# A change to a kernel

A Trainium2 kernel in raw Bass. Each change is traced through the code before it is run; then its result is given, and at the end why.

## The inputs

From the reference program:

~~~python
kernel_name = 'mk_prb_d1_jaxref_r4_0d889c'
_drawn_inputs = setup_inputs
def setup_inputs(seed: int=0):
    np.random.seed(seed)
    _w = jnp.asarray
    def _L0_attn_setup():
        import jax, jax.numpy as jnp
        import numpy as np
        B, S, E, H = (2, 512, 512, 16)
        NOPE, ROPE, VD = (128, 64, 128)
        QH = NOPE + ROPE
        LORA = 128
        ROPE_THETA = 10000.0
        EPS = 1e-06
        def _rope(xp, cos, sin):
            d2 = xp.shape[-1] // 2
            x1, x2 = (xp[..., :d2], xp[..., d2:])
            return jnp.concatenate([x1 * cos - x2 * sin, x2 * cos + x1 * sin], axis=-1)
        key = jax.random.key(seed)
        ks = jax.random.split(key, 5)
        sd = lambda n: 1.0 / np.sqrt(n)
        return {'x': jax.random.normal(ks[0], (B, S, E), jnp.float32), 'wq': jax.random.normal(ks[1], (E, H * QH), jnp.float32) * sd(E), 'wkv_a': jax.random.normal(ks[2], (E, LORA + ROPE), jnp.float32) * sd(E), 'wkv_b': jax.random.normal(ks[3], (LORA, H * (NOPE + VD)), jnp.float32) * sd(LORA), 'wo': jax.random.normal(ks[4], (H * VD, E), jnp.float32) * sd(H * VD), 'kv_norm_scale': jnp.ones((LORA,), jnp.float32)}
    _L0_attn_in = _L0_attn_setup()
    def _L0_ffn_setup():
        import math
        import jax, jax.numpy as jnp
        import numpy as np
        DIM = 512
        RANK = 8
        B, T = (4, 1024)
        def _orthogonal(key, n):
            a = jax.random.normal(key, (n, n), dtype=jnp.float32)
            q, r = jnp.linalg.qr(a)
            q = q * jnp.sign(jnp.diagonal(r))[None, :]
            return q
        key = jax.random.key(seed)
        kx, kf = jax.random.split(key)
        x = jax.random.normal(kx, (B, T, DIM), dtype=jnp.float32)
        fkeys = jax.random.split(kf, RANK)
        factors = jnp.stack([_orthogonal(fkeys[r], DIM) * (r + 1) ** (-0.5) for r in range(RANK)])
        bias = jnp.zeros((DIM,), dtype=jnp.float32)
        return {'x': x, 'factors': factors, 'bias': bias}
    _L0_ffn_in = _L0_ffn_setup()
    _d = {'L0_attn_x': _L0_attn_in['x'], 'L0_attn_wq': _L0_attn_in['wq'], 'L0_attn_wkv_a': _L0_attn_in['wkv_a'], 'L0_attn_wkv_b': _L0_attn_in['wkv_b'], 'L0_attn_wo': _L0_attn_in['wo'], 'L0_attn_kv_norm_scale': _L0_attn_in['kv_norm_scale'], 'L0_ffn_factors': _L0_ffn_in['factors'], 'L0_ffn_bias': _L0_ffn_in['bias']}
    _x0 = _d['L0_attn_x']
    _d['L0_attn_x'] = jax.random.normal(jax.random.fold_in(jax.random.key(seed), 1), (1, 2048, 512), dtype=_x0.dtype)
    del _x0
    return _d
def setup_inputs(seed=0):
    import zlib
    import numpy as np
    out = dict(_drawn_inputs(seed))
    spreads = {'L0_attn_kv_norm_scale': (1.0, 0.2), 'L0_ffn_bias': (0.0, 0.1)}
    factors = {}
    for name, (base, spread) in spreads.items():
        noise = np.random.default_rng([zlib.crc32(name.encode()), seed]).standard_normal(out[name].shape)
        drawn = base * np.exp(spread * noise) if base else spread * noise
        out[name] = jnp.asarray(drawn.astype(out[name].dtype))
    for name, factor in factors.items():
        out[name] = (out[name] * factor).astype(out[name].dtype)
    return out
~~~

## The kernel

This version passes the check below. Parts that the changes do not touch are left out, as marked.

~~~python
from contextlib import ExitStack
import numpy as np
import concourse.bass as bass
from concourse import mybir
F32, F32R = mybir.dt.float32, mybir.dt.float32r
F16, BF16 = mybir.dt.float16, mybir.dt.bfloat16
ALU = mybir.AluOpType
ACT = mybir.ActivationFunctionType
AX_X = mybir.AxisListType.X
P = 128
S, E, H = 2048, 512, 16
NOPE, ROPE, VD, LORA, RANK = 128, 64, 128, 128, 8
QH, HALF = NOPE + ROPE, ROPE // 2
CH = 512
NT, NC, KE, QT = S // P, S // CH, E // P, CH // P
NP = NT // 2
SCALE = QH ** -0.5
NEG = -1.0e30
XS, VS, KS, WS, PS, BACK = 2.0 ** 10, 2.0 ** 12, 2.0 ** 8, 2.0 ** 15, 2.0 ** 15, 2.0 ** -14
RS = XS * WS * BACK
HEADROOM = float(np.log(PS))
TINY = 1.0e-30
ROOT, FOURTH = float(0x5F3759DF), float(0x2FA00000)
I32 = mybir.dt.int32
NF = RANK * KE
ORDER = (3, 2, 1, 0)
NU = NC * H
FFN = tuple(range(NT // 2, NT)) + tuple(range(QT, 2 * QT)) + tuple(range(QT))
SBANKS, OB, MB = 4, 4, 5
MBANKS = 3
NEX, NST = 4, 8
def chunk(i):
    return ORDER[i // H]
def pieces(c, r):
    w = [CH] * c + [(r + 1) * P]
    if c and r == 0:
        w[c - 1:] = [CH - P, 2 * P]
    return [(sum(w[:p]), n) for p, n in enumerate(w)]
FIRST = [sum(QT * (chunk(m) + 1) for m in range(i)) for i in range(NU + 1)]
PIECES = FIRST[NU]
def piece(i, r, p):
    return FIRST[i] + r * (chunk(i) + 1) + p
def shrink(c):
    return 2.0 ** -(24 + (0, 1, 2, 2)[c])
def rows_done(R):
    i, r = divmod(R, QT)
    return piece(i, r, chunk(i)) + 1
def pe_at(e):
    return (e - 1, 0) if e % H == 0 else (e - 2, 3)
def value_tiles(i, r):
    if not 1 <= i <= NU:
        return range(0)
    n = QT * (chunk(i - 1) + 1)
    c = chunk(i) if i < NU else 0
    cuts = (0, 0, 0, 0, n) if c == 0 else (0, 0, 0, n // 2, n) if c == 1 else (0, 0, n // 3, 2 * n // 3, n)
    return range(cuts[r], cuts[r + 1])
def fills(i, r):
    out = []
    if r == 0:
        if i + 1 < NU:
            out.append(("q", i + 1))
        if 1 <= i <= H:
            out.append(("nv", i - 1))
        if i and i % 2 == 0 and i + 2 < H:
            out.append(("nrm", i + 2))
    if i == NU - 1:
        out += [("out", (i - 2) * QT + t) for t in range(QT) if r == 3]
    elif 2 <= i:
        out.append(("out", (i - 2) * QT + r))
    if r == 0:
        if i % 2 and i + 2 < H:
            out.append(("tq", i + 2))
        if i == 0:
            out += [("sqk", 2), ("sqf", 0)]
        if i // H == NC - 1 and i + 1 < NU and (i + 1) % H:
            out.append(("parts", i + 1))
    if i == 0 and r >= 2:
        out += [("ffn", n) for n in range((r - 2) * QT, (r - 1) * QT)]
    for k in range(2, NC):
        if i == k * H + 4:
            out.append(("ffn", k * QT + r))
    if r == 1:
        if i == 0:
            out.append(("nrm", 2))
        if i % 2 == 0 and i + 2 < H:
            out.append(("wpe", i + 2))
        if i == 0:
            out.append(("nf", 0))
        if i % 2 == 0 and i + 2 < H:
            out.append(("tq", i + 2))
        if i + 2 <= H + 2:
            out.append(("tkv", i + 2))
        if 1 <= i <= H:
            out += [("wo", i - 1), ("wo_low", i - 1)]
        if H <= i <= NU:
            out.append(("den", i - 1))
        if i // H < NC - 1 and i + 1 < NU and (i + 1) % H:
            out.append(("parts", i + 1))
        if i % 2 and i + 3 < H:
            out += [("sk", i + 3), ("sqp", i + 3)]
    if r == 2 and i % 2 == 0 and i + 2 < H:
        out.append(("wpe_low", i + 2))
    for e in range(2, NU, 2):
        if (i, r) == pe_at(e):
            out.append(("pe", e))
    if value_tiles(i, r):
        out.append(("pv", (i - 1, value_tiles(i, r))))
    if r == 2:
        if 1 <= i <= H:
            out.append(("wvo", i - 1))
        if i + 2 < H:
            out.append(("wabs", i + 2))
        if i + 1 < NU and (i + 1) % H == 0:
            out.append(("parts", i + 1))
        if i % 2 and i + 3 < H:
            out += [("sq0", i + 3), ("sqk", i + 3)]
        if 4 <= i + 3 <= H + 2:
            out.append(("sv", i + 3))
    if r == 3:
        if 1 <= i < H:
            out.append(("den", i - 1))
        if i < H:
            out += [("sqv", i), ("sqo", i)]
        if i % 2 and i + 3 < H:
            out.append(("sq1", i + 3))
    if i == 0:
        out += [("bias", n) for n in range(2 * QT) if min((n + 1) // 3, 2) == r]
    for k in range(2, NC):
        if i == k * H + 1:
            out.append(("bias", k * QT + r))
    return out
IN_BANKS = ("q", "pe", "tkv", "wvo", "tq", "wabs", "out", "ffn", "nf")
SOON = {"nv": 0, "nrm": 1, "out": 2, "tq": 3, "q": 4}
def bank_order():
    pre = []
    for t in range(NT + 4):
        if t < NT:
            pre.append(("xt", t))
        if t == 0:
            pre.append(("na", 0))
        if t == 7:
            pre.append(("nrm", 0))
        if t in (8, 11):
            pre += [("tq", t // 3 - 2), ("tkv", t // 3 - 2)]
        if t in (10, 13):
            pre.append(("wabs", t // 3 - 3))
        if t % 2 == 1 and 0 <= t // 2 - 2 < NP:
            pre.append(("kT", t // 2 - 2))
        if t == NT + 1:
            pre.append(("pe", 0))
        if t == NT + 2:
            pre.append(("q", 0))
    body = [k for i in range(NU + 2) for r in range(QT) for k in fills(i, r) if k[0] in IN_BANKS]
    return pre, body
def build(nc, x, wq, wkv_a, wkv_b, wo, kvs, factors, bias, rope_t, rope_n, out):
    ctx = ExitStack()
    with ctx:
        def sb(name, shape, dt):
            return ctx.enter_context(nc.sbuf_tensor(name, shape, dt))
        kTh = sb("kTh", [P, S], F16)
        kTl = sb("kTl", [P, S], F16)
        kRh = sb("kRh", [P, S], F16)
        kRl = sb("kRl", [P, S], F16)
        vH = sb("vH", [P, NT, LORA], F16)
        vL = sb("vL", [P, NT, LORA], F16)
        xT = sb("xT", [P, 2, KE, CH], F16)
        acc = sb("acc", [P, 2, QT, E], F32)
        st = sb("st", [P, NST, QT, 2, P], F16)
        ex = sb("ex", [P, NEX, CH], F32)
        wA = sb("wA", [P, 2, 2, E], F16)
        wP = sb("wP", [P, 2, E], F16)
        wa = sb("wa", [P, 2, KE, QH], F16)
        wX = sb("wX", [P, 2, E], F16)
        wKV = sb("wKV", [P, 2, 2 * P], F16)
        wsq = sb("wsq", [P, 2, KE, P], F32)
        wso = sb("wso", [P, E], F32)
        wsp = sb("wsp", [P, KE, P], F32)
        wsk = sb("wsk", [P, 4, P], F32)
        wsv = sb("wsv", [P, 2, P], F32)
        sqr = sb("sqr", [P, KE * CH], BF16)
        sqs = sb("sqs", [P, E + P], BF16)
        nrm = sb("nrm", [P, 4], F32)
        rows = sb("rows", [P, 2], F32)
        nra = sb("nra", [P, 1], F32)
        nrf = sb("nrf", [P, 1], F32)
        lat = sb("lat", [P, 5], F32)
        fsc = sb("fsc", [P, 4], F32)
        tot = sb("tot", [P, H // 2, 8], F32)
        scales = sb("scales", [P, H // 2, 5], F32)
        nv = sb("nv", [P, 2], F32)
        vtot = sb("vtot", [P, H, 6], F32)
        vsc = sb("vsc", [P, H, 3], F32)
        rtmp = sb("rtmp", [P, 2, QT], F32)
        ones = sb("ones", [P, P], F32)
        tiny = sb("tiny", [P, 1], F32)
        tab = sb("tab", [P, 2, CH], F32)
        rot = sb("rot", [P, 2, CH], F32)
        junk = sb("junk", [P, CH], BF16)
        gm = sb("gm", [P, 4, NC], F32)
        rm = sb("rm", [P, 4], F32)
        nm = sb("nm", [P, 4], F32)
        ssum = sb("ssum", [P, 2, QT, NC], F32)
        tsum = sb("tsum", [P, 2, QT], F32)
        rden = sb("rden", [P, 2, QT], F32)
        ident = sb("ident", [P, P], F32)
        cmask = sb("cmask", [P, CH], BF16)
        eps = sb("eps", [P, 3], F32)
        scl = sb("scl", [P, 2], F32)
        head = sb("head", [P, 1], F32)
        stats = sb("stats", [P, NT, 6], F32)
        mv = sb("mv", [P, NT, 2], F32)
        rstd = sb("rstd", [P, 3, NT], F32)
        ssq = sb("ssq", [P, 3, NT], F32)
        ps = ctx.enter_context(nc.psum_tensor("ps", [P, 8, CH], F32))
        q = sb("q", [P, 2, 3, CH], F16)
        with ExitStack() as stage_one:
            bias_sb = stage_one.enter_context(nc.sbuf_tensor("bias_all", [P, E], F32))
            ropen = stage_one.enter_context(nc.sbuf_tensor("ropen", [P, NT, 3, HALF], F32))
            kt_sb = stage_one.enter_context(nc.sbuf_tensor("kt", [P, 2, 2, 2 * P], F32))
            biasb = bias_sb[:, :]
            kt = [kt_sb[:, n, :, :] for n in range(2)]
        wV = sb("wV", [P, 2, 2, E], F16)
        oT = sb("oT", [P, 2, CH], F16)
        gap = sb("gap", [P, 3 * E], F32)
        with nc.sbuf_tensor("early", [P, 2, 4, 2, KE, CH], F16) as region:
# ... lines 226 to 236 left out
        wA_d = nc.dram_tensor("w_abs", [H, P, 2, E], F16).ap()
        wV_d = nc.dram_tensor("w_vo", [H, P, 2, E], F16).ap()
        wP_d = nc.dram_tensor("w_pe", [H // 2, P, 2, E], F16).ap()
        xT_d = nc.dram_tensor("x_t", [NC - 1, P, 2 * KE, CH], F16).ap()
        ff_d = nc.dram_tensor("f_sum", [P, 2 * KE, CH], F16).ap()
# ... lines 242 to 257 left out
        z = {n: ctx.enter_context(nc.semaphore("s_" + n)) for n in names}
        pre_uses, body_uses = bank_order()
        NPRE = len(pre_uses)
        uses = pre_uses + body_uses
        use = {k: n for n, k in enumerate(uses)}
        bank_of = [[MB, MB + 1, MB + 2, OB][n % 4] if n < NPRE else MB + (n - NPRE) % MBANKS
                   for n in range(len(uses))]
        def f(ap):
            return ap.bitcast(F32)
        def bank(key):
            return ps[:, bank_of[use[key]], :]
        def norm_sums(kind, n):
            if (kind, n) in use:
                return bank((kind, n))[:, 0:4]
            return ps[:, OB, 0:4] if kind == "nrm" else ps[:, OB, 4:6]
        def by4(ap):
            return ap.rearrange("p (k n) -> p k n", k=KE)
        def latent_bank(p2):
            return ps[:, p2 % 2, 0:2 * QH].rearrange("p (t n) -> p t n", t=2)
        def x_part(c, hl):
            return (xT if c == ORDER[0] else early[c])[:, hl, :, :]
        def x_tile(t, hl):
            return x_part(t // QT, hl)[:, :, (t % QT) * P:(t % QT + 1) * P]
        def x_in(t):
            c = t // QT
            if c in ORDER[:2]:
                return acc[:, ORDER.index(c), t % QT, :]
            return acc_st[:, c, t % QT, :]
        def residual(t):
            return acc[:, ORDER.index(t // QT) % 2, t % QT, :]
        def s_bank(n):
            return ps[:, n % SBANKS, :]
        def stage(n, keys):
            return st[:, n % NST, 0:keys // P, :, :]
        def landed(n):
            return z[f"d_pT{n % NST}"], 16 * (n // NST + 1)
        def pair(i):
            return i % H // 2
        def kv_cols(m):
            return slice(0 if m < H else P, 2 * P if m >= 3 else P)
        block = ctx.enter_context(nc.Block())
        @block.tensor
        def _(e):
            def three(o, a, b, first=True, last=True):
                e.matmul(o, a[0], b[0], start=first, stop=False)
                e.matmul(o, a[0], b[1], start=False, stop=False)
                return e.matmul(o, a[1], b[0], start=False, stop=last)
            def count(key):
                return key[1] // 2 + 1 if key[0] in ("pe", "nrm") else key[1] + 1
            def free_bank(key):
                n = use[key]
                before = [m for m in range(max(0, n - 8), n) if bank_of[m] == bank_of[n]]
                if before:
                    e.wait_ge(z["v_" + uses[before[-1]][0]], count(uses[before[-1]]))
                return bank(key)
            def outputs_bank_left():
                last = [k for k, b in zip(pre_uses, bank_of) if b == OB][-1]
                e.wait_ge(z["v_" + last[0]], count(last))
            def wq_transpose(h):
                b = free_bank(("tq", h))
                e.wait_ge(z[f"d_wq{h % 2}"], 16 * (h // 2 + 1))
                for k4 in range(KE):
                    ins = e.transpose(b[:, k4 * P:(k4 + 1) * P], wsq[:, h % 2, k4, :], ident[:, :])
                ins.then_inc(z["p_tq"], 1)
            def kv_transpose(m):
# ... lines 323 to 329 left out
                ins.then_inc(z["p_tkv"], 1)
            def norm(key, ready, columns):
                if key in use:
                    free_bank(key)
                elif key == ("nrm", 2):
                    outputs_bank_left()
                elif key == ("nv", 0):
                    e.wait_ge(z["v_nrm"], 2)
                elif key[0] == "nv":
                    e.wait_ge(z["v_o"], key[1])
                for name in ready:
                    e.wait_ge(z[name], count(key))
                e.matmul(norm_sums(*key)[:, 0:columns.shape[-1]], ones[:, :], columns, start=True, stop=True).then_inc(
                    z["p_" + key[0]], 1)
            def w_abs(h):
                b = free_bank(("wabs", h))
                e.wait_ge(z["v_tq"], h + 1)
                e.wait_ge(z["v_tkv"], h + 1)
                for k4 in range(KE):
                    cols = slice(k4 * P, (k4 + 1) * P)
                    ins = three(b[:, cols], [wX[:, a, cols] for a in range(2)], [wKV[:, a, 0:P] for a in range(2)])
                ins.then_inc(z["p_wabs"], 1)
            def w_vo(h):
                b = free_bank(("wvo", h))
                e.wait_ge(z["v_wo"], h + 1)
                e.wait_ge(z["v_tkv"], h + 4)
                three(b, [wKV[:, a, P:2 * P] for a in range(2)], [wV[:, h % 2, a, :] for a in range(2)]).then_inc(
                    z["p_wvo"], 1)
            def transpose_x(t):
                b = free_bank(("xt", t))
                e.wait_ge(z["a_xn"], t + 1)
                for k4 in range(KE):
                    ins = e.transpose(b[:, k4 * P:(k4 + 1) * P], xn[:, t % 2, k4 * P:(k4 + 1) * P], ident[:, :])
                ins.then_inc(z["p_xt"], 1)
# ... lines 364 to 383 left out
            def ffn(n):
# ... lines 385 to 390 left out
                for k4 in range(KE):
                    x4 = [(x_tile(t, a) if n < 2 * QT else xT[:, a, :, (t % QT) * P:(t % QT + 1) * P])[:, k4, :]
                          for a in range(2)]
                    ins = three(b, x4, [ff[:, a, k4, :] for a in range(2)], k4 == 0, k4 == KE - 1)
                ins.then_inc(z["p_ffn"], 1)
            def q_latent(i):
                b = free_bank(("q", i))
                if i < H:
                    e.wait_ge(z["v_wabs"], i + 1)
                else:
                    e.wait_ge(z[f"d_lA{i % 2}"], 16 * ((i - H) // 2 + 1))
                    if i % H == 0:
# ... lines 403 to 407 left out
            def q_rope(i):
                b = free_bank(("pe", i))
                if i < H:
                    e.wait_ge(z["v_wpe"], i // 2 + 1)
                else:
                    e.wait_ge(z["d_lP"], 16 * ((i - H) // 2 + 1))
                for k4 in range(KE):
# ... lines 415 to 457 left out
            def head_output(n):
# ... lines 459 to 461 left out
                if i < H:
                    e.wait_ge(z["v_wvo"], i + 1)
                else:
                    e.wait_ge(z[f"d_lV{i % 2}"], 16 * ((i - H) // 2 + 1))
                three(b, [oT[:, a, t * P:(t + 1) * P] for a in range(2)],
                      [wV[:, i % 2, a, :] for a in range(2)]).then_inc(z["p_out"], 1)
            def fill(kind, n):
                if kind == "q":
                    q_latent(n)
                elif kind == "pe":
                    q_rope(n)
                elif kind == "pv":
                    values(*n)
                elif kind == "out":
                    head_output(n)
                elif kind == "wvo":
                    w_vo(n)
                elif kind == "tq":
                    wq_transpose(n)
                elif kind == "tkv":
                    kv_transpose(n)
                elif kind == "wabs":
                    w_abs(n)
                elif kind == "ffn":
                    ffn(n)
                elif kind == "nrm":
                    norm((kind, n), ("a_sqp", "a_sq0", "a_sq1", "a_r8"), nrm[:, :])
                elif kind == "nf":
                    norm((kind, n), ("a_sqf",), nrf[:, :])
                elif kind == "nv":
                    norm((kind, n), ("a_sqv", "a_sqo"), nv[:, :])
            e.wait_ge(z["g_const"], 1)
            for t in range(NT + 4):
# ... lines 495 to 499 left out
                if t == 7:
                    norm(("nrm", 0), ("a_sqp", "a_sq0", "a_sq1", "a_r8"), nrm[:, :])
                if t in (8, 11):
                    wq_transpose(t // 3 - 2)
# ... lines 504 to 514 left out
            for i in range(NU + 2):
                for r in range(QT):
                    if i < NU:
                        for p in range(chunk(i) + 1):
                            scores(i, r, p)
                    for kind, n in fills(i, r):
                        fill(kind, n)
        @block.scalar
        def _(e):
            def normalize(t):
                e.wait_ge(z["v_nmr"], t // 2 + 1)
                if t >= 2:
                    e.wait_ge(z["p_xt"], t - 1)
                e.activation(xn[:, t % 2, :], x_in(t), ACT.Identity, bias=rstd[:, 2, t:t + 1],
                             scale=rstd[:, 1, t:t + 1]).then_inc(z["a_xn"], 1)
            def norm_scale(p2):
                ts = slice(2 * p2, 2 * p2 + 2)
                e.wait_ge(z["v_var"], p2 + 1)
                e.activation(rstd[:, 0, ts], mv[:, ts, 1], ACT.Sqrt, bias=eps[:, 0:1],
                             scale=XS ** -2).then_inc(z["a_sd"], 1)
# ... lines 535 to 557 left out
            def value_parts(p2):
                ts = slice(2 * p2, 2 * p2 + 2)
                e.wait_ge(z["a_kk"], p2 + 1)
                e.activation(vH[:, ts, :], kt[p2 % 2][:, :, 0:LORA], ACT.Copy).then_inc(z["a_vH"], 1)
            def keys(p2):
                b = bank(("kT", p2))
                cols = slice(2 * p2 * P, (2 * p2 + 2) * P)
                e.wait_ge(z["p_kT"], p2 + 1)
                e.activation(kTh[:, cols], b[:, 0:2 * P], ACT.Copy, scale=KS / VS)
                e.activation(kRh[:, cols], b[:, 2 * P:4 * P], ACT.Copy).then_inc(z["a_kT"], 1)
            def transpose_x(t):
                e.wait_ge(z["p_xt"], t + 1)
                e.activation(x_tile(t, 0), by4(bank(("xt", t))), ACT.Copy).then_inc(z["a_xt"], 1)
            def square_sum(w, at, total):
                return e.activation(sqr[:, at:at + w.shape[-1]], w, ACT.Square, accum_out=total)
            def squares(kind, i):
                w, at, total, load, loads = {
                    "sqp": (wsp[:, :, :].rearrange("p k n -> p (k n)"), 0, nrm[:, 2:3], "d_wp", 64),
                    "sq0": (wsq[:, 0, :, :].rearrange("p k n -> p (k n)"), E, nrm[:, 0:1], "d_wq0", 16),
                    "sq1": (wsq[:, 1, :, :].rearrange("p k n -> p (k n)"), 2 * E, nrm[:, 1:2], "d_wq1", 16),
                    "sqk": (wsk[:, i % 4:i % 4 + 2, :].rearrange("p a n -> p (a n)"), 3 * E, rows[:, 0:1], "g_sk", 1)}[kind]
                e.wait_ge(z[load], loads * (i // 2 + 1))
# ... lines 580 to 585 left out
                if kind == "sqk":
# ... lines 587 to 590 left out
                    e.wait_ge(z["a_r4"], i // 2 + 1)
                    e.activation(nrm[:, 3:4], rows[:, 1:2], ACT.Square).then_inc(z["a_r8"], 1)
            def factor_squares():
                e.wait_ge(z["g_fac"], NF - KE)
                for kind in ("sqp", "sq0", "sq1", "sqk"):
                    e.wait_ge(z["a_" + kind], 2)
                square_sum(fsum.rearrange("p k n -> p (k n)"), 0, nrf[:, :]).then_inc(z["a_sqf"], 1)
            def w_pe(i):
                e.wait_ge(z["v_tau"], i // 2 + 1)
                if i:
                    e.wait_ge(z["p_pe"], i // 2)
                    e.wait_ge(z["d_sP"], 16 * (i // 2))
                e.activation(by4(wP[:, 0, :]), wsp[:, :, :], ACT.Identity, bias=eps[:, 2:3],
                             scale=scales[:, i // 2, 4:5]).then_inc(z["a_wpe"], 1)
# ... lines 605 to 612 left out
            def value_squares(kind, h):
# ... lines 614 to 616 left out
                if h:
                    e.wait_ge(z["p_nv"], h)
                    e.wait_ge(z["a_" + kind], h)
                at0 = 0 if kind == "sqv" else 1
                e.activation(sqs[:, at:at + n], w, ACT.Square, accum_out=nv[:, at0:at0 + 1]).then_inc(
                    z["a_" + kind], 1)
            def q_latent(i):
                e.wait_ge(z["p_q"], i + 1)
                e.activation(q[:, i % 2, 0, :], bank(("q", i)), ACT.Copy, scale=BACK).then_inc(z["a_q"], 1)
            def rope_parts(i):
                e.wait_ge(z["g_rot"], i // 2 + 1)
                if i >= 2:
                    e.wait_ge(z["p_s"], FIRST[i - 1])
                e.activation(q[:, i % 2, 2, :], rot[:, 0, :], ACT.Copy).then_inc(z["a_parts"], 1)
            def exps(i, r, p):
                n = piece(i, r, p)
                k0, keys = pieces(chunk(i), r)[p]
                if p == 0:
                    e.wait_ge(z["v_nm"], i * QT + r + 1)
                    if r == 0 and i >= 2:
                        e.wait_ge(z["v_den"], i - 1)
                if n >= NEX:
                    e.wait_ge(z["g_pL"], n - NEX + 1)
                e.activation(ex[:, n % NEX, 0:keys], s_bank(n)[:, 0:keys], ACT.Exp,
                             bias=nm[:, (i * QT + r) % 4:(i * QT + r) % 4 + 1], scale=scales[:, pair(i), 2:3],
                             accum_out=ssum[:, i % 2, r, p:p + 1]).then_inc(z["a_exp"], 1)
            def high_parts(i, r, p):
                n = piece(i, r, p)
                k0, keys = pieces(chunk(i), r)[p]
                if n >= NST:
                    e.wait_ge(*landed(n - NST))
                e.wait_ge(z["a_exp"], n + 1)
                e.activation(stage(n, keys)[:, :, 0, :], ex[:, n % NEX, 0:keys].rearrange("p (t n) -> p t n", n=P),
                             ACT.Copy).then_inc(z["a_pH"], 1)
            def read_output(i):
                e.wait_ge(z["p_pv"], i + 1)
                if i:
                    e.wait_ge(z["p_out"], i * QT)
                e.activation(oT[:, 0, :], ps[:, OB, :], ACT.Copy, scale=shrink(chunk(i))).then_inc(z["a_o"], 1)
            def fill(kind, n):
                if kind == "q":
                    q_latent(n)
                elif kind == "parts":
                    rope_parts(n)
                elif kind == "pv":
                    if n[1].stop == QT * (chunk(n[0]) + 1):
                        read_output(n[0])
                elif kind == "wo":
                    w_o(n)
                elif kind == "wpe":
                    w_pe(n)
                elif kind == "nf":
                    factors_high()
                elif kind in ("sqp", "sq0", "sq1", "sqk"):
                    squares(kind, n)
                elif kind in ("sqo", "sqv"):
                    value_squares(kind, n)
                elif kind == "sqf":
                    factor_squares()
            def factors_high():
                e.wait_ge(z["v_fsc"], 1)
                e.activation(ff[:, 0, :, :], fsum, ACT.Identity, bias=eps[:, 2:3], scale=fsc[:, 1:2]).then_inc(
                    z["a_ff"], 1)
            e.wait_ge(z["g_zero"], 1)
            e.activation(ssq[:, 0, 0:1], eps[:, 0:1], ACT.Sqrt, bias=eps[:, 0:1])
            e.wait_ge(z["g_const"], 1)
            norm_scale(0)
            normalize(0)
            norm_scale(1)
            e.wait_ge(z["d_wa"], 16)
            square_sum(wa_f.rearrange("p k n -> p (k n)"), 0, nra[:, :]).then_inc(z["a_sqa"], 1)
            for t in range(NT + 4):
                p = t // 2
                if t + 1 < NT:
                    normalize(t + 1)
                if t < NT:
                    transpose_x(t)
                if t == 0:
                    e.wait_ge(z["v_lat"], 1)
                    e.activation(wa[:, 0, :, :], wa_f, ACT.Identity, bias=eps[:, 2:3], scale=lat[:, 0:1]).then_inc(
                        z["a_wa"], 1)
                if t % 2 == 0 and 0 <= p - 2 < NP:
                    latent_scale(p - 2)
                    value_parts(p - 2)
                if t == 3:
                    e.wait_ge(z["a_sqa"], 1)
                    squares("sqk", 0)
                    squares("sq0", 0)
                if t == 5:
                    squares("sq1", 0)
                    squares("sqp", 0)
                if t == 12:
                    w_pe(0)
                if t == NT:
                    squares("sq0", 2)
                    squares("sq1", 2)
                if t == NT + 1:
                    squares("sqp", 2)
                if t == NT + 3:
                    q_latent(0)
                if t % 2 == 1 and 0 <= p - 2 < NP:
                    keys(p - 2)
                if t % 2 == 1 and 0 <= p - 1 < NP:
                    latent(p - 1)
                if t % 2 == 1 and p + 2 < NP:
                    norm_scale(p + 2)
            rope_parts(0)
            for i in range(NU + 2):
                for r in range(QT):
                    last = chunk(i) if i < NU else -1
                    for p in range(last + 1):
                        exps(i, r, p)
                        if p:
                            high_parts(i, r, p - 1)
                        if p == 2 and r < 2:
                            for kind, n in fills(i, r):
                                if kind in ("q", "wo", "parts", "sqv"):
                                    fill(kind, n)
                    if last >= 0:
                        high_parts(i, r, last)
                    for kind, n in fills(i, r):
                        if last < 2 or r >= 2 or kind not in ("q", "wo", "parts", "sqv"):
                            fill(kind, n)
        @block.vector
        def _(e):
            def norm_stats(p2):
                e.wait_ge(z[f"d_x{p2 % 2}"], 16 * (p2 // 2 + 1))
                for t in range(2 * p2, 2 * p2 + 2):
                    ins = e.bn_stats(stats[:, t, :], x_in(t))
                ins.then_inc(z["v_bn"], 1)
                e.wait_ge(z["v_bn"], p2 + 1)
                for t in range(2 * p2, 2 * p2 + 2):
                    ins = e.bn_aggr(mv[:, t, :], stats[:, t, :])
                ins.then_inc(z["v_var"], 1)
            def norm_scale(p2):
                ts = slice(2 * p2, 2 * p2 + 2)
                e.wait_ge(z["a_sd"], p2 + 1)
                e.reciprocal(rstd[:, 1, ts], rstd[:, 0, ts]).then_inc(z["v_rstd"], 1)
                e.wait_ge(z["v_rstd"], p2 + 1)
                e.scalar_tensor_tensor(out=rstd[:, 2, ts], in0=mv[:, ts, 0], scalar=-1.0, in1=rstd[:, 1, ts],
                                       op0=ALU.mult, op1=ALU.mult).then_inc(z["v_nmr"], 1)
            def root(y, n):
                return e.tensor_scalar(y.bitcast(I32), n.bitcast(I32), -0.5, ROOT, ALU.mult, ALU.add)
            def fourth_root(y, n):
                return e.tensor_scalar(y.bitcast(I32), n.bitcast(I32), 0.25, FOURTH, ALU.mult, ALU.add)
            def scale_pair(i):
                t, sc = tot[:, i // 2, :], scales[:, i // 2, :]
                b = norm_sums("nrm", i)
                e.wait_ge(z["p_nrm"], i // 2 + 1)
                e.tensor_reduce(t[:, 0:1], b[:, 0:3], AX_X, ALU.add)
                e.tensor_tensor(t[:, 1:2], b[:, 3:4], tiny[:, :], ALU.max).then_inc(z["v_nrm"], 1)
                e.wait_ge(z["v_nrm"], i // 2 + 1)
                fourth_root(t[:, 2:3], t[:, 1:2]).then_inc(z["v_fourth"], 1)
                e.wait_ge(z["v_fourth"], i // 2 + 1)
                e.tensor_tensor(t[:, 1:2], t[:, 2:3], lat[:, 4:5], ALU.add).then_inc(z["v_prod"], 1)
                e.wait_ge(z["v_prod"], i // 2 + 1)
                root(t[:, 3:5], t[:, 0:2]).then_inc(z["v_root"], 1)
                e.wait_ge(z["v_root"], i // 2 + 1)
                e.tensor_tensor(t[:, 5:6], t[:, 3:4], t[:, 4:5], ALU.mult)
                e.tensor_scalar(sc[:, 0:2], t[:, 3:5], WS, None, ALU.mult).then_inc(z["v_w2"], 1)
                e.wait_ge(z["v_w2"], i // 2 + 1)
                e.reciprocal(t[:, 6:7], t[:, 5:6]).then_inc(z["v_inv"], 1)
                e.scalar_tensor_tensor(out=sc[:, 4:5], in0=t[:, 5:6], scalar=WS * KS / RS, in1=lat[:, 2:3],
                                       op0=ALU.mult, op1=ALU.mult).then_inc(z["v_tau"], 1)
                e.wait_ge(z["v_inv"], i // 2 + 1)
                c = SCALE / (WS * XS * BACK * KS)
                e.tensor_scalar(sc[:, 2:3], t[:, 6:7], c, None, ALU.mult)
                e.tensor_scalar(sc[:, 3:4], t[:, 6:7], -c, None, ALU.mult).then_inc(z["v_scale"], 1)
            def scale_value(h):
                t, sc = vtot[:, h, :], vsc[:, h, :]
                e.wait_ge(z["p_nv"], h + 1)
                if h % 2 and h + 3 < H:
                    e.wait_ge(z["p_nrm"], (h + 3) // 2 + 1)
                e.tensor_tensor(t[:, 0:2], norm_sums("nv", h), tiny[:, :].broadcast_to([P, 2]), ALU.max).then_inc(
                    z["v_nv"], 1)
                e.wait_ge(z["v_nv"], h + 1)
                root(t[:, 2:4], t[:, 0:2]).then_inc(z["v_vroot"], 1)
                e.wait_ge(z["v_vroot"], h + 1)
                e.tensor_tensor(t[:, 4:5], t[:, 2:3], t[:, 3:4], ALU.mult)
                e.tensor_scalar(sc[:, 0:2], t[:, 2:4], WS, None, ALU.mult).then_inc(z["v_vw"], 1)
                e.wait_ge(z["v_vw"], h + 1)
                e.reciprocal(sc[:, 2:3], t[:, 4:5]).then_inc(z["v_vsc"], 1)
            def scale_latent():
                e.wait_ge(z["p_na"], 1)
                e.tensor_tensor(lat[:, 0:1], bank(("na", 0))[:, 0:1], tiny[:, :], ALU.max).then_inc(z["v_na"], 1)
                e.wait_ge(z["v_na"], 1)
                e.tensor_scalar(lat[:, 4:5], lat[:, 0:1], (KS / RS) ** 2, None, ALU.mult)
                root(lat[:, 3:4], lat[:, 0:1]).then_inc(z["v_aroot"], 1)
                e.wait_ge(z["v_aroot"], 1)
                e.tensor_scalar(lat[:, 0:1], lat[:, 3:4], WS, None, ALU.mult)
                e.scalar_tensor_tensor(out=lat[:, 1:2], in0=lat[:, 3:4], scalar=1e-6 * (WS * XS / VS) ** 2,
                                       in1=lat[:, 3:4], op0=ALU.mult, op1=ALU.mult)
                e.reciprocal(lat[:, 2:3], lat[:, 3:4]).then_inc(z["v_lat"], 1)
            def scale_factors():
                e.wait_ge(z["p_nf"], 1)
                e.tensor_tensor(fsc[:, 1:2], bank(("nf", 0))[:, 0:1], tiny[:, :], ALU.max).then_inc(z["v_nf"], 1)
                e.wait_ge(z["v_nf"], 1)
                root(fsc[:, 0:1], fsc[:, 1:2]).then_inc(z["v_froot"], 1)
                e.wait_ge(z["v_froot"], 1)
                e.tensor_scalar(fsc[:, 3:4], fsc[:, 0:1], WS * XS * float(RANK) ** 0.5, None, ALU.mult)
                e.tensor_scalar(fsc[:, 1:2], fsc[:, 0:1], WS, None, ALU.mult).then_inc(z["v_fsc"], 1)
                e.wait_ge(z["v_fsc"], 1)
                e.reciprocal(fsc[:, 2:3], fsc[:, 3:4])
                e.wait_ge(z["a_ff"], 1)
                e.scalar_tensor_tensor(out=ff[:, 1, :, :], in0=fsum, scalar=fsc[:, 1:2], in1=ff[:, 0, :, :],
                                       op0=ALU.mult, op1=ALU.subtract).then_inc(z["v_ff"], 1)
            def wq_transpose(h):
                b = bank(("tq", h))
                e.wait_ge(z["p_tq"], h + 1)
                if h:
                    e.wait_ge(z["p_wabs"], h)
                e.wait_ge(z["v_w2"], h // 2 + 1)
# ... lines 829 to 864 left out
            def w_pe(i):
                e.wait_ge(z["a_wpe"], i // 2 + 1)
                e.scalar_tensor_tensor(out=by4(wP[:, 1, :]), in0=wsp[:, :, :], scalar=scales[:, i // 2, 4:5],
                                       in1=by4(wP[:, 0, :]), op0=ALU.mult, op1=ALU.subtract).then_inc(z["v_wpe"], 1)
# ... lines 869 to 875 left out
            def w_o(h):
                e.wait_ge(z["a_wo"], h + 1)
                e.scalar_tensor_tensor(out=wV[:, h % 2, 1, :], in0=wso[:, :], scalar=vsc[:, h, 1:2],
                                       in1=wV[:, h % 2, 0, :], op0=ALU.mult, op1=ALU.subtract).then_inc(z["v_wo"], 1)
            def transpose_x(t):
                e.wait_ge(z["a_xt"], t + 1)
                e.tensor_tensor(x_tile(t, 1), by4(bank(("xt", t))), x_tile(t, 0), ALU.subtract).then_inc(
                    z["v_xt"], 1)
# ... lines 884 to 903 left out
            def value_parts(p2):
                ts = slice(2 * p2, 2 * p2 + 2)
                e.wait_ge(z["a_vH"], p2 + 1)
                e.tensor_tensor(vL[:, ts, :], kt[p2 % 2][:, :, 0:LORA], vH[:, ts, :], ALU.subtract).then_inc(
                    z["v_vL"], 1)
# ... lines 909 to 923 left out
            def q_latent(i):
                e.wait_ge(z["a_q"], i + 1)
                e.scalar_tensor_tensor(out=q[:, i % 2, 1, :], in0=bank(("q", i)), scalar=BACK, in1=q[:, i % 2, 0, :],
                                       op0=ALU.mult, op1=ALU.subtract).then_inc(z["v_q"], 1)
# ... lines 928 to 937 left out
            def maxima(i, r, p):
# ... lines 939 to 942 left out
                R = i * QT + r
                m = gm[:, R % 4, p:p + 1]
                e.wait_ge(z["p_s"], n + 1)
                if p < c:
                    e.tensor_reduce(m, b, AX_X, ALU.max).then_inc(z["v_max"], 1)
                else:
                    e.tensor_tensor_reduce(out=b, in0=b, in1=cmask[:, CH - keys:CH], scale=1.0, scalar=NEG,
                                           op0=ALU.add, op1=ALU.max, accum_out=m).then_inc(z["v_max"], 1)
            def row_max(i, r):
                c = chunk(i)
                R = i * QT + r
                m = gm[:, R % 4, 0:1]
                e.wait_ge(z["v_max"], piece(i, r, c) + 1)
                if c:
                    m = rm[:, R % 4:R % 4 + 1]
                    e.tensor_reduce(m, gm[:, R % 4, 0:c + 1], AX_X, ALU.max).then_inc(z["v_rm"], 1)
                    e.wait_ge(z["v_rm"], min(R + 1, QT * H * (NC - 1)))
                if R >= 4:
                    e.wait_ge(z["a_exp"], rows_done(R - 4))
                if i < H and r == 0:
                    e.wait_ge(z["v_scale"], i // 2 + 1)
                e.scalar_tensor_tensor(out=nm[:, R % 4:R % 4 + 1], in0=m, scalar=scales[:, pair(i), 3:4], in1=head[:, 0:1],
                                       op0=ALU.mult, op1=ALU.add).then_inc(z["v_nm"], 1)
# ... lines 966 to 978 left out
            def read_output(i):
                e.wait_ge(z["a_o"], i + 1)
                e.scalar_tensor_tensor(out=oT[:, 1, :], in0=ps[:, OB, :], scalar=shrink(chunk(i)), in1=oT[:, 0, :],
                                       op0=ALU.mult, op1=ALU.subtract).then_inc(z["v_o"], 1)
            def head_output(n):
                i, t = divmod(n, QT)
                k = i // H
                a = acc[:, k % 2, t, :]
                if i % H == 0 and k >= 2:
                    e.wait_ge(z["g_bias"], k * QT + t + 1)
                if i % H == 3 and k >= 2:
                    e.wait_ge(z["v_ffn"], k * QT + t + 1)
                if n >= QT:
                    e.wait_ge(z["v_out"], n - QT + 1)
                e.wait_ge(z["v_den"], i + 1)
                e.wait_ge(z["p_out"], n + 1)
                e.scalar_tensor_tensor(out=a, in0=bank(("out", n)), scalar=rden[:, i % 2, t:t + 1], in1=a,
                                       op0=ALU.mult, op1=ALU.add).then_inc(z["v_out"], 1)
            def fill(kind, n):
                if kind == "q":
                    q_latent(n)
                elif kind == "pe":
                    q_rope(n)
                elif kind == "out":
                    head_output(n)
                elif kind == "den":
                    denominators(n)
                elif kind == "wvo":
                    w_vo(n)
                elif kind == "tq":
                    wq_transpose(n)
                elif kind == "tkv":
                    kv_transpose(n)
                elif kind == "wabs":
                    w_abs(n)
                elif kind == "wpe_low":
                    w_pe(n)
                elif kind == "ffn":
                    ffn(n)
                elif kind == "nrm":
                    scale_pair(n)
                elif kind == "nv":
                    scale_value(n)
                elif kind == "wo_low":
                    w_o(n)
                elif kind == "nf":
                    scale_factors()
            norm_stats(0)
            norm_scale(0)
            norm_stats(1)
            norm_scale(1)
            for t in range(NT + 4):
                p = t // 2
                if t % 2 == 0 and 0 <= p - 2 < NP:
                    latent(p - 2)
                if t < NT:
                    transpose_x(t)
                if t == 0:
                    scale_latent()
                if t == 1:
                    e.wait_ge(z["a_wa"], 1)
                    e.scalar_tensor_tensor(out=wa[:, 1, :, :], in0=wa_f, scalar=lat[:, 0:1], in1=wa[:, 0, :, :],
                                           op0=ALU.mult, op1=ALU.subtract).then_inc(z["v_wa"], 1)
                if t == 4:
                    e.wait_ge(z["d_scl"], 16)
                    e.tensor_scalar(scl[:, 1:2], scl[:, 0:1], 1.0 / VS, None, ALU.mult).then_inc(z["v_scl"], 1)
                if t == 7:
                    scale_pair(0)
                if t in (8, 11):
                    wq_transpose(t // 3 - 2)
                    kv_transpose(t // 3 - 2)
                if t in (10, 13):
                    w_abs(t // 3 - 3)
                if t % 2 == 0 and 0 <= p - 2 < NP:
                    value_parts(p - 2)
                if t == 13:
                    w_pe(0)
                if t == NT + 2:
                    q_rope(0)
                if t == NT + 3:
                    q_latent(0)
                if t % 2 == 1 and 0 <= p - 2 < NP:
                    keys(p - 2)
                if p + 2 < NP:
                    if t % 2 == 0:
                        norm_stats(p + 2)
                    else:
                        norm_scale(p + 2)
            for i in range(NU + 2):
                for r in range(QT):
                    if i < NU:
                        for p in range(chunk(i) + 1):
                            maxima(i, r, p)
                        row_max(i, r)
                    if r == 0 and 2 <= i:
                        read_output(i - 2)
                    for kind, n in sorted(fills(i, r), key=lambda work: SOON.get(work[0], len(SOON)) if i < H else 0):
                        fill(kind, n)
        @block.gpsimd
        def _(e):
            def factor(i):
                r, k4 = divmod(i, KE)
                if r == 0:
                    return
                if i == KE:
                    e.wait_ge(z["d_w"], 16 * KE)
                n = (i - KE) % 4
                e.wait_ge(z[f"d_f{n}"], 16 * ((i - KE) // 4 + 1))
                if r > 1:
                    e.wait_ge(z["g_fac"], i - 2 * KE + 1)
                e.tensor_tensor(fsum[:, k4, :], fsum[:, k4, :], fland[:, n, :], ALU.add).then_inc(z["g_fac"], 1)
            def add_bias(n):
                a = residual(FFN[n])
                if n == 0:
                    e.wait_ge(z["d_bias"], 16)
                    e.wait_ge(z["a_xn"], NT)
                elif n == 2 * QT:
                    e.wait_ge(z["d_bias2"], 16)
                if n >= 2 * QT and n % QT == 0:
                    e.wait_ge(z["d_acc"], 16 * (n // QT - 1))
                e.tensor_tensor(a, a, biasb if n < 2 * QT else wso[:, :], ALU.add).then_inc(z["g_bias"], 1)
            def scale_keys(i):
                e.wait_ge(z["d_scl"], 16)
                for n in range(2):
                    e.wait_ge(z[f"d_wk{i % 4 + n}"], 16 * (i // 4 + 1))
                w = wsk[:, i % 4:i % 4 + 2, :].rearrange("p a n -> p (a n)")
                e.tensor_tensor(w, w, scl[:, 0:1].broadcast_to([P, 2 * P]), ALU.mult).then_inc(z["g_sk"], 1)
            def scale_values(m):
                e.wait_ge(z["v_scl"], 1)
                e.wait_ge(z[f"d_wv{m % 2}"], 16 * ((m - 1) // 2))
                e.tensor_tensor(wsv[:, m % 2, :], wsv[:, m % 2, :], scl[:, 1:2].broadcast_to([P, P]), ALU.mult).then_inc(
                    z["g_sv"], 1)
            def q_rope(i):
                e.wait_ge(z["v_pe"], i // 2 + 1)
                e.tensor_tensor(rot[:, 0, :], rot[:, 0, :], rot[:, 1, :], ALU.add).then_inc(z["g_rot"], 1)
            def rope_parts(i):
                e.wait_ge(z["a_parts"], i + 1)
                if i == 0:
                    e.wait_ge(z["g_rot"], 1)
                else:
                    r = 2 if i % H == 0 else 1 if i < (NC - 1) * H else 0
                    e.wait_ge(z["g_pL"], piece(i - 1, r, chunk(i - 1)) + 1)
                hi = q[:, i % 2, 2, :]
                for half in range(2):
                    src = slice((2 * half + i % 2) * HALF, (2 * half + i % 2 + 1) * HALF)
                    dst = slice((2 * half + 1 - i % 2) * HALF, (2 * half + 2 - i % 2) * HALF)
                    e.tensor_tensor(hi[dst, :], rot[src, 0, :], hi[src, :], ALU.subtract).then_inc(
                        z["g_parts"], 1)
                    e.wait_ge(z["g_parts"], 2 * i + half + 1)
            def low_parts(i, r, p):
                n = piece(i, r, p)
                k0, keys = pieces(chunk(i), r)[p]
                s = stage(n, keys)
                e.wait_ge(z["a_pH"], n + 1)
                e.tensor_tensor(s[:, :, 1, :], ex[:, n % NEX, 0:keys].rearrange("p (t n) -> p t n", n=P),
                                s[:, :, 0, :], ALU.subtract).then_inc(z["g_pL"], 1)
            e.memset(eps[:, 0:1], 1e-5 * XS ** -2)
            e.memset(eps[:, 2:3], 0.0)
            e.memset(ones[:, :], 1.0)
            e.memset(tiny[:, :], TINY)
            e.memset(head[:, :], HEADROOM)
            e.memset(cmask[:, :], 0.0)
            e.memset(ident[:, :], 0.0).then_inc(z["g_zero"], 1)
            e.wait_ge(z["g_zero"], 1)
            e.affine_select(out=ident[:, :], in_=ident[:, :], compare_op=ALU.not_equal, fill=1.0, base=0,
                            pattern=[[-1, P]], channel_multiplier=1)
            e.affine_select(out=cmask[:, :], in_=cmask[:, :], compare_op=ALU.is_ge, fill=NEG, base=CH - P,
                            pattern=[[-1, CH]], channel_multiplier=1).then_inc(z["g_const"], 1)
            scale_keys(0)
            for i in range(NF):
                factor(i)
            scale_keys(2)
            scale_values(3)
            q_rope(0)
            rope_parts(0)
            for i in range(NU + 1):
                for r in range(QT):
                    if i < NU:
                        for p in range(chunk(i) + 1):
                            low_parts(i, r, p)
                    for kind, n in fills(i, r):
                        if kind == "sk":
                            scale_keys(n)
                        elif kind == "sv":
                            scale_values(n)
                        elif kind == "pe":
                            q_rope(n)
# ... lines 1166 to 1170 left out
        def _(e):
            wqv = wq.rearrange("(k p) n -> p k n", p=P)
            def load_x(p2):
# ... lines 1174 to 1176 left out
                c = p2 // 2
                dst = (acc[:, ORDER.index(c), t:t + 2, :] if c in ORDER[:2] else acc_st[:, c, t:t + 2, :])
                e.dma_start(dst, x[2 * p2 * P:(2 * p2 + 2) * P, :].rearrange("(t p) n -> p t n", p=P)).then_inc(
                    z[f"d_x{p2 % 2}"], 16)
            def load_wq(h):
                if h >= 2:
                    e.wait_ge(z["p_tq"], h - 1)
                    e.wait_ge(z[f"a_sq{h % 2}"], h // 2)
                e.dma_start(wsq[:, h % 2, :, :], wqv[:, :, h * QH:h * QH + NOPE]).then_inc(z[f"d_wq{h % 2}"], 16)
            def load_wk(m):
                if m >= 4:
                    e.wait_ge(z["p_tkv"], m - 3)
                    e.wait_ge(z["a_sqk"], (m - 4) // 2 + 1)
                e.dma_start(wsk[:, m % 4, :], wkv_b[:, m * 2 * P:m * 2 * P + P]).then_inc(z[f"d_wk{m % 4}"], 16)
            def load_wv(m):
                if m > 4:
                    e.wait_ge(z["p_tkv"], m - 1)
                    e.wait_ge(z["a_sqv"], m - 4)
                e.dma_start(wsv[:, m % 2, :], wkv_b[:, (m - 3) * 2 * P + P:(m - 2) * 2 * P]).then_inc(z[f"d_wv{m % 2}"], 16)
            def load_wo(h):
                if h:
                    e.wait_ge(z["v_wo"], h)
                e.dma_start(wso[:, :], wo[h * VD:(h + 1) * VD, :]).then_inc(z["d_wo"], 16)
# ... lines 1200 to 1216 left out
            def load_table(c):
                e.dma_start(tab[:, :, :], rope_t[:, :, c * CH:(c + 1) * CH]).then_inc(z["d_tab"], 16)
            def store_abs(h):
                e.wait_ge(z["v_wabs"], h + 1)
                e.dma_start(wA_d[h], wA[:, h % 2, :, :]).then_inc(z[f"d_sA{h % 2}"], 16)
            def store_vo(h):
                e.wait_ge(z["v_wvo"], h + 1)
                e.dma_start(wV_d[h], wV[:, h % 2, :, :]).then_inc(z[f"d_sV{h % 2}"], 16)
            def store_pe(i):
                e.wait_ge(z["v_wpe"], i // 2 + 1)
                e.dma_start(wP_d[i // 2], wP[:, :, :]).then_inc(z["d_sP"], 16)
            def load_abs(i):
                if i < H + 2:
                    e.wait_ge(z[f"d_sA{i % 2}"], 16 * (H // 2))
                e.wait_ge(z["p_q"], i - 1)
                e.dma_start(wA[:, i % 2, :, :], wA_d[i % H]).then_inc(z[f"d_lA{i % 2}"], 16)
            def load_vo(i):
                if i < H + 2:
                    e.wait_ge(z[f"d_sV{i % 2}"], 16 * (H // 2))
                e.wait_ge(z["p_out"], (i - 1) * QT)
                e.dma_start(wV[:, i % 2, :, :], wV_d[i % H]).then_inc(z[f"d_lV{i % 2}"], 16)
            def load_pe(i):
                if i == H:
                    e.wait_ge(z["d_sP"], 16 * (H // 2))
                e.wait_ge(z["p_pe"], i // 2)
                e.dma_start(wP[:, :, :], wP_d[i % H // 2]).then_inc(z["d_lP"], 16)
# ... lines 1243 to 1249 left out
            def load_residual(k):
                e.wait_ge(z["d_out"], 16 * QT * (k - 1))
                rows = x[ORDER[k] * CH:(ORDER[k] + 1) * CH, :]
                e.dma_start(acc[:, k % 2, :, :], rows.rearrange("(t p) n -> p t n", p=P)).then_inc(z["d_acc"], 16)
            def load_bias(dst, sem):
                e.dma_start(dst, bias.rearrange("(a n) -> a n", a=1).broadcast_to([P, E])).then_inc(z[sem], 16)
            def load_factors():
                e.wait_ge(z["p_pv"], 2 * H)
                e.dma_start(ff.rearrange("p a k n -> p (a k) n"), ff_d).then_inc(z["d_ff"], 16)
            def store_chunk(c):
                e.wait_ge(z["v_xt"], QT * (c + 1))
                e.dma_start(xT_d[c], early[c].rearrange("p a k n -> p (a k) n")).then_inc(z["d_xTs"], 16)
            def store_output(k, t):
                e.wait_ge(z["v_out"], (k * H + H - 1) * QT + t + 1)
                row = ORDER[k] * CH + t * P
                e.dma_start(out[row:row + P, :], acc[:, k % 2, t, :]).then_inc(z["d_out"], 16)
# ... lines 1266 to 1364 left out
            for n in range(NST):
                e.wait_ge(z[f"d_pT{n}"], 16 * len(range(n, PIECES, NST)))
            e.wait_ge(z["d_sA0"], 16 * (H // 2))
            e.wait_ge(z["d_sV0"], 16 * (H // 2))
def rope_tables():
# ... lines 1370 to 1374 left out
    by_row[:, 0] = np.tile(cos.T, (4, 1))
# ... lines 1376 to 1378 left out
def kernel(L0_attn_x, L0_attn_wq, L0_attn_wkv_a, L0_attn_wkv_b, L0_attn_wo, L0_attn_kv_norm_scale,
# ... lines 1380 to 1389 left out
    ins = [nc.dram_tensor(n + "_in", a.shape, F32, kind="ExternalInput").ap() for n, a in arrays.items()]
    out = nc.dram_tensor("layer_out", (S, E), F32, kind="ExternalOutput").ap()
# ... lines 1392 to 1395 left out
~~~

## The check

Each version is built for the chip and then run in the instruction-level simulator with its race detector on. The run must end, and the outputs must be finite and agree with the reference within bounds. A version can fail by a data race, a semaphore race, a deadlock, NaN or inf, wrong values, a read of memory that it has not written, or a refusal by the build. The simulator fills memory that was never written with NaN and refuses most reads of bytes that still belong to an earlier tile.

## Change 1, to the kernel above

~~~diff
--- before.py
+++ after.py
@@ -130,7 +130,7 @@
             out.append(("bias", k * QT + r))
     return out
 IN_BANKS = ("q", "pe", "tkv", "wvo", "tq", "wabs", "out", "ffn", "nf")
-SOON = {"nv": 0, "nrm": 1, "out": 2, "tq": 3, "q": 4}
+SOON = {"nv": 0, "out": 1, "tq": 2, "q": 3, "nrm": 4}
 def bank_order():
     pre = []
     for t in range(NT + 4):
@@ -724,6 +724,10 @@
             for i in range(NU + 2):
                 for r in range(QT):
                     last = chunk(i) if i < NU else -1
+                    soon = last == 0 and r == 3 and i % 2
+                    for kind, n in fills(i, r):
+                        if soon and kind == "pv":
+                            fill(kind, n)
                     for p in range(last + 1):
                         exps(i, r, p)
                         if p:
@@ -735,6 +739,8 @@
                     if last >= 0:
                         high_parts(i, r, last)
                     for kind, n in fills(i, r):
+                        if soon and kind == "pv":
+                            continue
                         if last < 2 or r >= 2 or kind not in ("q", "wo", "parts", "sqv"):
                             fill(kind, n)
         @block.vector
~~~

### Trace

1. The diff, hunk by hunk.
 - Hunk 1 alters the ranks in `SOON`: "out" 2 to 1, "tq" 3 to 2, "q" 4 to 3, "nrm" 1 to 4, "nv" unchanged. The only printed user is the VectorE `sorted(fills(i, r), ...)` for `i < H`. It touches the order of `scale_value`, `head_output`, `wq_transpose`, `q_latent` and `scale_pair`, with semaphores `v_nrm`, `v_w2`, `v_scale`, `v_tau`, `v_tq` and bank `OB`.
 - Hunk 2 adds on ScalarE, for `last == 0`, `r == 3`, odd `i`, the "pv" fill before `exps`: `read_output`, `oT[:, 0, :]`, `a_o`, waits on `p_pv` and `p_out`.
 - Hunk 3 skips that "pv" in the later loop.

2. Hunk 1, trip i=0, r=0. `fills(0, 0)` gives q 1, sqk 2 and sqf 0; the "nv", "nrm" and "out" branches are not taken. VectorE handles only q there, so nothing moves in this trip.

3. Hunk 1, trip i=0, r=1. The conditions `if i == 0: out.append(("nrm", 2))` and `if i % 2 == 0 and i + 2 < H: out.append(("tq", i + 2))` both hold. The list therefore contains nrm 2, wpe 2, nf 0, tq 2 and further kinds. The old ranks 1 and 3 put nrm 2 ahead of tq 2. The new ranks are 4 and 2, so VectorE issues `wq_transpose(2)` before `scale_pair(2)`. Kinds absent from `SOON` get `len(SOON)`, 5, and follow both.

4. Does `wq_transpose(2)` need anything that `scale_pair(2)` makes? VectorE's `wq_transpose` runs `e.wait_ge(z["v_w2"], h // 2 + 1)`; with h=2 the target is 2. The increment is `e.tensor_scalar(sc[:, 0:2], ...).then_inc(z["v_w2"], 1)` inside `scale_pair`. Calls so far: `scale_pair(0)` at `t == 7` in the preamble, so `v_w2` is 1. `fills(0, 0)` has no "nrm". The next call is `scale_pair(2)`, now behind the wait on the same queue.

5. Could another engine raise `v_w2`? The name appears as an increment only in `scale_pair`, a VectorE function. The Trainium skill describes each engine as having its own instruction stream and program counter, and VectorE's queue as strict FIFO. Hence the wait for 2 holds back the very instruction that would make it 2. It does not depend on timing.

6. Does some left-out line change this? The wait on `v_w2` is printed, and the left-out remainder of `wq_transpose` comes after it. The earlier waits there are `p_tq >= 3` and `p_wabs >= 2`; whichever holds first, the `v_w2` wait stays unmeetable.

7. Spread of the stop. TensorE has the matmul for nrm 2 and its `p_nrm` increment, but VectorE cannot consume it. `wabs 2` on TensorE waits `v_tq >= 3`, which VectorE never supplies. ScalarE's `w_pe(2)` waits `v_tau >= 2`, also from `scale_pair(2)`. Both engines stop as well.

8. The rest of hunk 1, middle trip i=4. At r=0 "nrm 6" is present and "tq 6" comes at r=1, so the reorder keeps nrm before its tq. For odd i=5, tq 7 at r=0 needs `v_w2 >= 4`, supplied by `scale_pair(6)` at i=4. The last pair, i=12 with nrm 14, behaves the same. Only i=0 puts both kinds of one pair in one r.
 The delay also leaves the sums in `OB` unread for longer at i=4; whether `values` waits for `v_nrm` is in left-out lines, so that is left undecided.

9. Hunk 2, first trip i=49, r=3. `chunk(49)` is 0, so `cuts` gives all tiles at r=3 and n is `(48, range(0, 4))`, whose stop equals `QT * 1`. `read_output(48)` waits `p_pv >= 49` and `p_out >= 192`. Does either need `exps(49, 3, 0)`, now issued later? The values concern head 48, whose four pieces were exponentiated in trip i=48. The 192 outputs are those through head 47, and `out` 191 stands in `fills(49, 3)` before "pv" on TensorE. `head_output(191)` on VectorE comes after `row_max(49, 3)`, whose `a_exp` wait is for the row of `R - 4`, already issued. No printed wait leads back to the delayed exponent.

10. Last trip i=63, r=3: the four outputs of head 61 precede "pv", and `p_out >= 248` is met by them. Hunk 3 then skips the same "pv", so `a_o` rises once per head. The body of `scores` and `values` is left out, but nothing printed closes a cycle here.

11. Weighing. The early-"pv" change holds on the printed lines, and the undecided `OB` point is at best possible and later. The self-wait of step 4 is certain on every schedule and is met in the first body head. The run is expected to stop with VectorE waiting for `v_w2` to reach 2.

Verdict before the run: it deadlocks (chance of passing: 2 in 100).

### Result

The version deadlocked.

~~~text
DeadlockException: Deadlock detected!
simulate(): machine quiescent with 29 timeline(s) still parked — deadlock:
  core 0 I-11256: parked on SemWait { wait: SyncWait { sync_type: semaphore, id: 175, ant_name: Some("s_v_tau"), wait_mode: sem_ge_imm, wait_value: Some(2), wait_reg: None }, receive_overhead_ns: 4 }
  core 0 I-15918: parked on SemWait { wait: SyncWait { sync_type: semaphore, id: 169, ant_name: Some("s_v_w2"), wait_mode: sem_ge_imm, wait_value: Some(2), wait_reg: None }, receive_overhead_ns: 7 }
  core 0 I-21089: parked on SemWait { wait: SyncWait { sync_type: semaphore, id: 143, ant_name: Some("s_a_pH"), wait_mode: sem_ge_imm, wait_value: Some(9), wait_reg: None }, receive_overhead_ns: 35 }
[cut]
~~~

## Trying a fix

Step 4 found this fault: I-15918, parked on `s_v_w2` for 2, is VectorE in `wq_transpose(2)`, ahead of the `scale_pair(2)` that would raise it. I-11256, parked on `s_v_tau` for 2, is ScalarE's `w_pe(2)` of step 7. The message is cut after `s_a_pH`.

~~~diff
--- before.py
+++ after.py
@@ -1079,5 +1079,6 @@
                     if r == 0 and 2 <= i:
                         read_output(i - 2)
-                    for kind, n in sorted(fills(i, r), key=lambda work: SOON.get(work[0], len(SOON)) if i < H else 0):
+                    for kind, n in sorted(fills(i, r), key=lambda work: SOON.get(work[0], len(SOON))
+                                          if i < H and work != ("nrm", 2) else 0):
                         fill(kind, n)
         @block.gpsimd
~~~

Only nrm 2 shares its row with the tq of its own pair, so giving it rank 0 restores the old order there and leaves the new ranks for nrm 4 to nrm 14. Those sums stay unread in `OB` past out and q; the wait that keeps `values` off them is in left-out lines, but likely is on `v_nrm`, since nrm already came after nv. That and the early `read_output` are the remaining risks. Chance of passing: 83 in 100.

The patched version passed the check.

The run confirms that the patch cures the fault: the simulator's run ends and the outputs agree; it was not run on a chip. It gives up the change's later place for nrm 2 alone and keeps nrm 4 to 14 behind out and q. Giving "nrm" a smaller number than "tq" in `SOON` would also remove this wait (not run). The forecast's `v_nrm` wait in `values` was a guess at left-out lines, which the run does not show. The kept rank order and the early "pv" were not tested apart.

## Why change 1 failed

A wait placed in a stream ahead of the sole increment that can meet it never ends; the Trainium skill's page on the big picture gives each engine its own stream. The ranks 1 for "nrm" and 3 for "tq" protected the passing kernel in trip `i == 0`, `r == 1`. On a chip this would hang too (not run): the skill's hang page names unsatisfiable semaphore waits as a cause.

The trace in hindsight. The forecast of a deadlock was right. Steps 4 and 5 decided it.

Step 2's "gives q 1, sqk 2 and sqf 0" is incomplete: `fills(0, 0)` also has bias 0 and bias 1, which VectorE ignores.

Step 7 misplaces TensorE's stop with "`wabs 2` on TensorE waits `v_tq >= 3`". Ffn 0 comes before it at `r == 2` and shares a bank with nf 0, so its `free_bank` (the call is likely in the left-out lines) waits `v_nf` at 1, which sits behind the same VectorE wait. Wabs 2 is not reached.

Step 8's `OB` doubt and step 10 lean on left-out lines. The patched version keeps the later nrm from nrm 4 on and the early "pv", and the simulator raised no fault there.

To carry over. When a sort reorders work on one engine's queue, check every trip in which a producer and its waiter share a list, the first trip above all, and see that the producer still comes first there.
